# A change to a kernel

A Trainium2 kernel in raw Bass. Each change is traced through the code before it is run; then its result is given, and at the end why.

## The inputs

From the reference program:

~~~python
kernel_name = 'mk_adaln_d2_jaxref_r8_89d2e4'
~~~

The reference program's inputs, by name, type and shape:

~~~text
L0_attn_inputs: float32 [1, 2048, 128]
L0_attn_WQ: float32 [128, 128]
L0_attn_WK: float32 [128, 128]
L0_attn_WV: float32 [128, 128]
L0_ffn_Wr: float32 [128, 16]
L0_ffn_br: float32 [16]
L0_ffn_W1: float32 [16, 128, 512]
L0_ffn_b1: float32 [16, 512]
L0_ffn_W2: float32 [16, 512, 128]
L0_ffn_b2: float32 [16, 128]
L0_c: float32 [1, 128]
L0_wmod: float32 [128, 768]
L1_attn_W_qkvb: float32 [3088, 128]
L1_attn_W_o: float32 [128, 1024]
L1_attn_ln_g: float32 [128]
L1_attn_ln_b: float32 [128]
L1_ffn_gate_w: float32 [128, 16]
L1_ffn_gate_b: float32 [16]
L1_ffn_w1: float32 [16, 128, 176]
L1_ffn_b1: float32 [16, 176]
L1_ffn_w3: float32 [16, 128, 176]
L1_ffn_b3: float32 [16, 176]
L1_ffn_w2: float32 [16, 176, 128]
L1_ffn_b2: float32 [16, 128]
L1_ffn_sw1: float32 [128, 352]
L1_ffn_sb1: float32 [352]
L1_ffn_sw3: float32 [128, 352]
L1_ffn_sb3: float32 [352]
L1_ffn_sw2: float32 [352, 128]
L1_ffn_sb2: float32 [128]
L1_c: float32 [1, 128]
L1_wmod: float32 [128, 768]
~~~

## The kernel

This version passes the check below. Parts that the changes do not touch are left out, as marked.

~~~python
from contextlib import ExitStack
import concourse.bass as bass
from concourse import mybir
ALU = mybir.AluOpType
ACT = mybir.ActivationFunctionType
AX_X = mybir.AxisListType.X
F32 = mybir.dt.float32
BF16 = mybir.dt.bfloat16
I32 = mybir.dt.int32
U32 = mybir.dt.uint32
P = 128
EPS = 1e-5
def after(eng, sem, n):
    if isinstance(n, int) and n <= 0:
        return
    eng.wait_ge(sem, n)
def settle(eng, passed):
    eng.sem_inc(passed, 1)
def run_tiles(eng, n, unroll, work):
    deepest = max(lag for lag, _ in work)
    head = (-(-deepest // unroll) + 1) * unroll
    for s in range(head):
        for lag, stage in work:
            if 0 <= s - lag:
                stage(s - lag, (s - lag) % unroll, (s - lag) // unroll)
    with eng.Fori(head // unroll, n // unroll) as j:
        for u in range(unroll):
            for lag, stage in work:
                stage(unroll * j + (u - lag), (u - lag) % unroll, j + (u - lag) // unroll)
    for s in range(n, n + deepest):
        for lag, stage in work:
            if s - lag < n:
                stage(s - lag, (s - lag) % unroll, (s - lag) // unroll)
def build(nc, x, WQ, WK, WV, Wr0, br0, W1, b1, W2, b2, c01, wmod0, wmod1,
          WqkvbT, WoT, ln_g, ln_b, Wr1, br1, w1, b1e, w3, b3e, w2, b2e,
          sw1, sb1, sw3, sb3, sw2, sb2, out):
    T, D = x.shape
    NT = T // P
    E = Wr0.shape[1]
    H0 = W1.shape[2]
    C0 = H0 // P
    H1 = w1.shape[2]
    K1 = H1 // 2
# ... lines 44 to 51 left out
    TOPK = 2
    NB = 8
    SLOTS = -(-(TOPK * T // P + E - 1) // NB) * NB
# ... lines 55 to 63 left out
    with ExitStack() as ctx:
        def sb(name, shape, dt=F32):
            return ctx.enter_context(nc.sbuf_tensor(name, shape, dt))
        def sem(name):
            return ctx.enter_context(nc.semaphore(name))
# ... lines 69 to 72 left out
        W1s = big[:, 0:E * H0]
        W2s = big[:, E * H0:2 * E * H0]
        o13, o2, ob = 0, 2 * E * H1, 2 * E * H1 + 2 * E * D
        w13s = big[:, o13:o13 + 2 * E * H1]
        w2s = big[0:K1, o2:o2 + 2 * E * D]
        bias_big = sb("bias_big", [P, E * H0])
        b2B = sb("b2B", [P, E * D])
# ... lines 80 to 92 left out
        before = sb("before", [P, P], BF16)
# ... lines 94 to 104 left out
        gB = sb("gB", [P, 2, 2, D])
# ... lines 106 to 110 left out
        gates = sb("gates", [P, 2, NT, 2])
# ... lines 112 to 139 left out
        yg = [big[:, ob + 2 * D * b:ob + 2 * D * (b + 1)] for b in range(4)]
# ... lines 141 to 152 left out
        ld_w0, ld_w1, ld_l1 = sem("ld_experts0"), sem("ld_experts1"), sem("ld_layer1")
# ... lines 154 to 166 left out
                "normed": sem(name + "_normed"),
            }
        def ln_measure(dve, n, src, t, b):
            settle(dve, passed)
            dve.bn_stats(n["stats"][:, b % 2, :], src).then_inc(n["moments"], 1)
            dve.wait_ge(n["moments"], 2 * t + 1)
            settle(dve, passed)
            dve.bn_aggr(n["mv"][:, b, :], n["stats"][:, b % 2, :]).then_inc(n["moments"], 1)
        def ln_deviation(act, n, t, b):
            act.wait_ge(n["moments"], 2 * t + 2)
            act.activation(n["r"][:, b, 0:1], n["mv"][:, b, 1:2], ACT.Ln, bias=eps[:, :]).then_inc(n["rstd"], 1)
            act.wait_ge(n["rstd"], 2 * t + 1)
            act.activation(n["r"][:, b, 1:2], n["r"][:, b, 0:1], ACT.Exp, scale=-0.5).then_inc(n["rstd"], 1)
        def ln_scale(dve, n, src, t, b):
            dve.wait_ge(n["rstd"], 2 * t + 2)
            dve.tensor_scalar(n["xn"][b], src, n["mv"][:, b, 0:1], n["r"][:, b, 1:2],
                              ALU.subtract, ALU.mult).then_inc(n["normed"], 1)
        PICK, RANK, GATE = 10, 4, 4
# ... lines 185 to 206 left out
                "picked": sem(n + "picked"),
                "exps": sem(n + "exps"),
                "rank": sem(n + "rank"),
                "placed": sem(n + "placed"),
# ... lines 211 to 217 left out
        def pe_transpose(pe, r, t, b):
            pe.wait_ge(r["ln"]["normed"], t + 1)
            after(pe, r["h"], t)
            pe.transpose(r["xT_ps"], r["ln"]["xn"][b], ident[:, :]).then_inc(r["xT"], 1)
        def act_modulate(act, r, t, b):
            act.wait_ge(r["xT"], t + 1)
            after(act, r["logits"], t - 1)
            act.activation(r["hb"][:, b % 2, :], r["xT_ps"], ACT.Identity,
                           bias=r["ss"][0], scale=r["ss"][1]).then_inc(r["h"], 1)
        def pe_logits(pe, r, t, b):
            pe.wait_ge(r["h"], t + 1)
            pe.matmul(r["logits_ps"][:, b % 2, :], r["hb"][:, b % 2, :], Wr[:, r["layer"], :],
                      start=True, stop=True).then_inc(r["logits"], 1)
        def dve_pick(dve, r, t, b, q):
# ... lines 232 to 264 left out
        def act_exps(act, r, t, b, q):
            if b % 2 == 0:
                return
            h, g = b // 2, 2 * q + b // 2
            act.wait_ge(r["picked"], PICK * g + 7)
            after(act, r["gated"], GATE * (g - 1))
            act.activation(r["ex"][:, h, :], r["dx"][:, h, :], ACT.Exp).then_inc(r["exps"], 1)
        def pe_rank(pe, r, t, b, q):
            if b % 2 == 0:
                return
            h, g = b // 2, 2 * q + b // 2
            pe.wait_ge(r["picked"], PICK * (g + 1))
            after(pe, r["placed"], RANK * (g - 1) + 2)
            for i in range(2):
                o = r["rank_ps"][:, i, :]
                pe.matmul(o, before[:, :], r["pick"][:, h, i, :], start=True, stop=False)
                if i:
                    pe.matmul(o, ones[:, :], r["pick"][:, h, 0, :], start=False, stop=False)
                pe.matmul(o, ones[:, :], macc[:, r["layer"], 0, :], start=False, stop=False)
                last = pe.matmul(o, ones[:, :], macc[:, r["layer"], 1, :], start=False, stop=True)
            last.then_inc(r["rank"], 1)
        def dve_place(dve, r, t, b, q):
# ... lines 287 to 293 left out
            dve.tensor_tensor(macc[:, r["layer"], :, :], macc[:, r["layer"], :, :], r["pick"][:, h, :, :],
                              ALU.add).then_inc(r["placed"], 1)
            dve.wait_ge(r["placed"], k + 1)
            dve.tensor_tensor(r["sel"][:, h, :, :, :], r["hot"][:, h, :, :, :],
                              r["rk"][:, h, :, :].unsqueeze(2).to_broadcast([P, 2, 2, E]),
                              ALU.mult).then_inc(r["placed"], 1)
# ... lines 300 to 302 left out
            dve.wait_ge(r["placed"], k + 3)
            dve.reduce_sum(r["pf"][:, h, :], r["sel"][:, h, :, :, :].rearrange("p i k e -> p (i k) e"),
                           AX_X).then_inc(r["placed"], 1)
# ... lines 306 to 308 left out
            dve.wait_ge(r["placed"], k + 4)
            dve.tensor_scalar(r["at"][:, h, :], r["pf"][:, h, :], 1.0, None, ALU.mult).then_inc(r["gated"], 1)
            dve.wait_ge(r["gated"], GATE * g + 2)
            dve.tensor_tensor(gates[:, r["layer"], bass.ds(t - 1, 2), :],
                              r["ex"][:, h, 2 * E:2 * E + 4].rearrange("p (i k) -> p i k", i=2),
                              r["se"][:, h, 1, :].unsqueeze(2).to_broadcast([P, 2, 2]),
                              ALU.mult).then_inc(r["gated"], 1)
        def pool_double(pool, r, t, b):
            pool.wait_ge(r["ln"]["normed"], t + 1)
            settle(pool, passed)
            pool.tensor_copy(rows[:, b, 1, 0:D], rows[:, b, 0, 0:D]).then_inc(r["doubled"], 1)
            pool.tensor_copy(rows[:, b, :, D:RW].rearrange("p k a -> p (k a)").bitcast(I32),
                             result_row[:, bass.ds(t, 1), :].rearrange("p a k -> p (a k)")).then_inc(r["doubled"], 1)
        def pool_send(pool, r, t, b, q):
            if b % 2 == 0:
                return
            h, g = b // 2, 2 * q + b // 2
            pool.wait_ge(r["gated"], GATE * g + 3)
            pool.wait_ge(r["doubled"], 2 * t + 2)
            settle(pool, passed)
            for i in range(2):
                for k in range(TOPK):
                    c = 2 * i + k
                    pool.indirect_dma_start(xs[r["layer"]], bass.IndirectOffsetOnAxis(r["at"][:, h, c:c + 1], 0),
                                            rows[:, b - 1 + i, k, :], None).then_inc(r["sent"][h], 16)
        outgoing = [rows[:, b, 0, 0:D] for b in range(4)]
        ln1, ln2, ln3, ln4, ln5 = (layer_norm(f"ln{k}", outgoing if k in (2, 5) else None) for k in range(1, 6))
        small = [bank[:, 6, 2 * E * i:2 * E * (i + 1)].rearrange("p (i e) -> p i e", i=2) for i in range(2)]
        router0 = router(0, ln2, (mcol[:, 0, 2:3], mcol[:, 0, 3:4]), *small,
                         bank[:, 5, 0:P])
        router1 = router(1, ln5, (mcol[:, 1, 2:3], mcol[:, 1, 3:4]), *small,
# ... lines 340 to 343 left out
        routers = [router0, router1]
# ... lines 345 to 353 left out
        e_x = [sem(f"e_x{b}") for b in range(NB)]
        e_y = [sem(f"e_y{b}") for b in range(NB)]
        e_xT, e_xTc, e_h, e_hb, e_hT, e_hTc, e_o, e_yo = (
# ... lines 357 to 363 stand in the diff
        DS = 9
        d_eb = sem("d_exp_beta")
        d_e, d_f, d_qk, d_sum = sem("d_exp"), sem("d_feature"), sem("d_qk"), sem("d_sums")
# ... lines 367 to 369 left out
        g_x, g_st = sem("g_x"), sem("g_stored")
        g_g = [sem(f"g_results{b}") for b in range(4)]
        def zero_rows(eng, l, first, count):
            eng.wait_ge(t_ready, l + 1)
            with eng.Fori(0, count // 4) as j:
                n = [eng.value_load(tbl[0:1, bass.ds(4 * j + (first + i + 2 * P), 1)], min_val=0, max_val=T)
                     for i in range(4)]
# ... lines 377 to 382 stand in the diff
            return xres[:, bass.ds(t * D, D)]
        block = ctx.enter_context(nc.Block())
        @block.sync
        def _(sp):
            sp.dma_start(cT[:, :], c01).then_inc(ld_c, 16)
            sp.dma_start(xres[:, :].rearrange("p (t d) -> p t d", d=D),
                         x.rearrange("(t p) d -> p t d", p=P)).then_inc(ld_x, 16)
            sp.dma_start(wmod[:, 0, :], wmod0).then_inc(ld_c, 16)
            sp.dma_start(wmod[:, 1, :], wmod1).then_inc(ld_c, 16)
            for k, w in enumerate((WQ, WK, WV)):
                sp.dma_start(Wa[:, k, :], w).then_inc(ld_attn, 16)
            for k, (w, b) in enumerate(((Wr0, br0), (Wr1, br1))):
                sp.dma_start(Wr[:, k, :], w).then_inc(ld_router, 16)
                sp.dma_start(brB[:, k, :], all_row(b, E)).then_inc(ld_router, 16)
            sp.dma_start(W1s.rearrange("p (e h) -> p e h", e=E), W1.rearrange("e d h -> d e h")).then_inc(ld_w0, 16)
            sp.dma_start(W2s.rearrange("p (e c d) -> p e c d", e=E, c=C0),
                         W2.rearrange("e (c p) d -> p e c d", p=P)).then_inc(ld_w0, 16)
            sp.dma_start(bias_big[:, :], all_row(b1.rearrange("e h -> (e h)"), E * H0)).then_inc(ld_w0, 16)
            sp.dma_start(b2B[:, :], all_row(b2.rearrange("e d -> (e d)"), E * D)).then_inc(ld_w0, 16)
            sp.dma_start(Wqkvb[:, :], WqkvbT).then_inc(ld_l1, 16)
            sp.dma_start(Wo[:, :, :], WoT.rearrange("(c p) d -> p c d", p=P)).then_inc(ld_l1, 16)
            for k, w in enumerate((ln_g, ln_b)):
                sp.dma_start(lnB[:, k, :], all_row(w, D)).then_inc(ld_l1, 16)
            for k, (w, b) in enumerate(((sw1, sb1), (sw3, sb3))):
                sp.dma_start(sw13[:, k, :], w).then_inc(ld_l1, 16)
                for c, (a, m) in enumerate(SC):
                    sp.dma_start(sb13[0:m, k, c:c + 1], b[a:a + m].rearrange("(p a) -> p a", a=1)).then_inc(ld_l1, 16)
            for c, (a, m) in enumerate(SC):
                sp.dma_start(sw2s[0:m, c, :], sw2[a:a + m, :]).then_inc(ld_l1, 16)
            sp.dma_start(sb2r[:, :], sb2.rearrange("(a n) -> a n", a=1)).then_inc(ld_l1, 16)
            sp.wait_ge(s_consts, 2)
            for l in range(2):
# ... lines 415 to 421 stand in the diff
                def load(t, b, q):
                    row = sp.value_load(tbl[0:1, bass.ds(t, 1)], min_val=0, max_val=ROWS - P)
                    if l or not (isinstance(t, int) and t < NB):
                        sp.wait_ge(e_xT, l * SLOTS + t - NB + 1)
                        settle(sp, passed)
                        sp.wait_ge(e_y[b], 16 * (l * (SLOTS // NB) + q))
                        settle(sp, passed)
                    sp.dma_start(xg[b], xs[l][bass.ds(row, P), :]).then_inc(e_x[b], 16)
# ... lines 430 to 435 stand in the diff
                        settle(sp, passed)
                    sp.dma_start(yg[b], ys[l].rearrange("(n k) d -> n (k d)", k=TOPK)[bass.ds(t * P, P), :]
                                 ).then_inc((d_g, g_g)[l][b], 16)
                    if l and (not isinstance(t, int) or t >= 3):
                        put(t - 3)
                def put(t):
# ... lines 442 to 448 stand in the diff
            sp.wait_ge(g_st, 16 * NT)
        @block.gpsimd
        def _(pool):
# ... lines 452 to 460 left out
            pool.iota(result_row[:, :, :], [[TOPK * P, NT], [1, TOPK]], base=0, channel_multiplier=TOPK)
# ... lines 462 to 482 left out
            def window(t, b, q):
# ... lines 484 to 486 left out
                pool.tensor_copy(hwin[:, b, :], hT[:, bass.ds(t * P, P)]).then_inc(a_win, 1)
            run_tiles(pool, NT, 2, [(2, window)])
            pool.wait_ge(a_kv, NT - 1)
            pool.tensor_copy(hwin[:, 0, 0:2 * BAND], hT[:, T:T + 2 * BAND]).then_inc(a_win, 1)
            def scale_w2(t, b, q):
# ... lines 492 to 501 stand in the diff
                    settle(pool, passed)
                    pool.indirect_dma_start(ys[l], bass.IndirectOffsetOnAxis(xg[b][:, D:RW].bitcast(I32), 0), yo[b], None,
# ... lines 504 to 509 stand in the diff
            def residual(t, b, q):
                pool.wait_ge(ln4["normed"], t + 1)
                pool.tensor_tensor(ya[b], ln4["xn"][b], lnG[:, 0, :], ALU.mult).then_inc(d_y, 1)
                pool.wait_ge(d_y, 3 * t + 1)
# ... lines 514 to 523 stand in the diff
            run_tiles(pool, SLOTS, NB, [(4, scatter_results(1))])
        @block.scalar
        def _(act):
            act.preload_act_table_set("natural_log_exp_and_others")
            act.wait_ge(ld_c, 48)
            act.activation(sc[:, 0, :], cT[:, :], ACT.Exp, scale=-1.0).then_inc(s_silu_act, 1)
            act.wait_ge(s_consts, 3)
            act.wait_ge(s_mod_ready, 1)
            def hidden(t, b, q):
                act.wait_ge(a_xT, t + 1)
                act.activation(hT[:, bass.ds(t * P + BAND, P)], bank[:, b, 0:P], ACT.Identity,
                               bias=mcol[:, 0, 0:1], scale=mcol[:, 0, 1:2],
                               accum_out=hsum[:, bass.ds(t, 1)]).then_inc(a_h, 1)
            def keys(t, b, q):
                act.wait_ge(a_kv, t + 1)
                act.copy(kT[:, bass.ds(t * P + BAND, P)], bank[:, 2 + b, 0:P]).then_inc(a_k, 1)
# ... lines 540 to 556 left out
            run_tiles(act, NT, 4, [(0, queries), (4, lambda t, b, q: act_modulate(act, router0, t, b)), (1, exps),
                                   (2, probs), (3, lambda t, b, q: ln_deviation(act, ln2, t, b)),
                                   (4, lambda t, b, q: act_exps(act, router0, t, b, q))])
            def tokens(l, scale_shift):
                def stage(t, b, q):
                    act.wait_ge(e_xT, l * SLOTS + t + 1)
                    after(act, e_h, l * SLOTS + t - 1)
                    act.activation(xgT[b % 2], bank[:, ends[b % 2], 0:P], ACT.Identity,
                                   bias=scale_shift[0], scale=scale_shift[1]).then_inc(e_xTc, 1)
                return stage
            def relu(t, b, q):
                act.wait_ge(e_hT, t + 1)
                after(act, e_o, t - 1)
# ... lines 570 to 593 stand in the diff
                                   ACT.Relu, scale=-1.0).then_inc(d_e, 1)
# ... lines 595 to 600 stand in the diff
                act.wait_ge(d_eb, 3 * t + 2)
                after(act, d_sum, DS * (t - 1) + 7)
                act.activation(eb[:, 2:4, :], eb[:, 0:2, :], ACT.Exp, scale=-1.0).then_inc(d_eb, 1)
            def values_turned(t, b, q):
                after(act, d_o, t)
                for k in range(2):
                    act.wait_ge(d_vT, 2 * t + k + 1)
                    act.copy(vT[:, k * 512:(k + 1) * 512], bank[:, 4 + k, :]).then_inc(d_vTc, 1)
            def keep(t, b, q):
# ... lines 610 to 621 stand in the diff
                    act.wait_ge(f_h, 2 * (len(SC) * t + c) + 1)
                    after(act, f_g, len(SC) * t)
                    act.activation(shT[c][0:m, :], bank[0:m, c, :], ACT.Silu,
                                   bias=sb13[0:m, 0, c:c + 1]).then_inc(f_a, 1)
            run_tiles(act, T // 512, 1, [(0, shared_silu)])
            def silu(t, b, q):
                act.wait_ge(e_hb, SLOTS + t + 1)
                act.wait_ge(e_hT, SLOTS + t - 1)
                act.activation(act1[b % 2], hb[b % 2][:, 0:H1], ACT.Silu).then_inc(e_silu, 1)
            def act_turned(t, b, q):
                act.wait_ge(e_hT, SLOTS + t + 1)
                act.wait_ge(e_o, SLOTS + t - 1)
                act.copy(hbT[b % 2][0:K1, 0:2 * P], bank[0:K1, 3 + b % 2, 0:2 * P]).then_inc(e_hTc, 1)
            run_tiles(act, SLOTS, NB, [(2, silu), (3, act_turned), (0, tokens(1, router1["ss"]))])
        @block.vector
        def _(dve):
            steps = [0]
            def link(ins):
                steps[0] += 1
                ins.then_inc(s_silu, 1)
                dve.wait_ge(s_silu, steps[0])
# ... lines 643 to 646 left out
            dve.tensor_copy(siluB[:, :, :], sc[:, 3, :].unsqueeze(2).to_broadcast([P, 2, P])).then_inc(s_mod_used, 1)
# ... lines 648 to 660 left out
            dve.tensor_tensor(Wa[:, 2, :], Wa[:, 2, :], gB[:, 0, 0, :], ALU.mult).then_inc(s_mod_ready, 1)
            dve.wait_ge(ld_x, 16)
            dve.wait_ge(s_consts, 3)
            def values(t, b, q):
                dve.wait_ge(a_kv, t + 1)
                dve.tensor_copy(V[:, bass.ds(t * D, D)], bank[:, 4 + b, 0:D]).then_inc(a_v, 1)
            run_tiles(dve, NT, 2, [(1, lambda t, b, q: ln_scale(dve, ln1, xt(t), t, b)), (4, values),
                                   (0, lambda t, b, q: ln_measure(dve, ln1, xt(t), t, b))])
            dve.wait_ge(a_kv, NT + 1)
            dve.tensor_copy(V[0:2 * BAND, NT * D:(NT + 1) * D], bank[0:2 * BAND, 4, 0:D]).then_inc(a_v, 1)
            dve.wait_ge(a_h, NT)
            dve.reduce_sum(st6[:, 0, 0:1], hsum[:, :], AX_X).then_inc(a_hs, 1)
            dve.wait_ge(a_hs, 1)
            dve.tensor_copy(hsumB[:, :], st6[:, 0, 0:1].to_broadcast([P, P])).then_inc(a_hs, 1)
# ... lines 675 to 677 left out
            def masked(t, b, q):
# ... lines 679 to 681 left out
                dve.tensor_tensor_reduce(sm[:, b % 2, :], bank[:, 1 + b % 2, 0:WIN], band[:, :],
                                         float(D) ** -0.5, 0.0, ALU.mult, ALU.max, st6[:, 0, b:b + 1]).then_inc(b_sm, 1)
                dve.wait_ge(b_sm, t + 1)
                dve.tensor_scalar(st6[:, 1, b:b + 1], st6[:, 0, b:b + 1], -1.0, None, ALU.mult).then_inc(b_nm, 1)
            def excess(t, b, q):
# ... lines 687 to 689 left out
                dve.scalar_tensor_tensor(st6[:, 4, b:b + 1], st6[:, 3, b:b + 1], float(T - WIN), st6[:, 2, b:b + 1],
                                         ALU.mult, ALU.add).then_inc(b_pp, 1)
                dve.wait_ge(b_pp, 3 * t + 2)
                dve.reciprocal(st6[:, 5, b:b + 1], st6[:, 4, b:b + 1]).then_inc(b_pp, 1)
            def attended(t, b, q):
                dve.wait_ge(b_o, t + 1)
                dve.wait_ge(b_pp, 3 * t + 3)
                dve.scalar_tensor_tensor(ao[:, :], vtot[:, :], st6[:, 3, b:b + 1], bank[:, 4, 0:D],
                                         ALU.mult, ALU.add).then_inc(b_ao, 1)
                dve.wait_ge(b_ao, t + 1)
                dve.scalar_tensor_tensor(xt(t), ao[:, :], st6[:, 5, b:b + 1], xt(t), ALU.mult, ALU.add).then_inc(b_x, 1)
            def measure2(t, b, q):
                dve.wait_ge(b_x, t + 1)
                ln_measure(dve, ln2, xt(t), t, b)
            def norm2(t, b, q):
                wait_rows_sent(dve, router0, t, b)
                ln_scale(dve, ln2, xt(t), t, b)
# ... lines 707 to 714 stand in the diff
                def step(k, ins):
                    ins.then_inc(t_dve, 1)
                    dve.wait_ge(t_dve, k0 + k)
                dve.wait_ge(t_cnt, l + 1)
                step(1, dve.tensor_scalar(tiles_int[:, 0, :], bank[0:E, 0, 0:P], float(P - 1), None, ALU.add))
# ... lines 720 to 724 left out
                step(6, dve.tensor_tensor(cumt[:, 2, :], cumt[:, 0, :], cumt[:, 1, :], ALU.mult))
                step(7, dve.reduce_sum(sl[:, 0:1], cumt[:, 1, :], AX_X))
                step(8, dve.reduce_max(sl[:, 1:2], cumt[:, 2, :], AX_X))
                step(9, dve.tensor_scalar(sl[:, 2:3], sl[:, 1:2], slot_id[:, :], -float(P), ALU.subtract, ALU.mult))
# ... lines 729 to 737 left out
            def biased(l, width):
                def stage(t, b, q):
                    e = expert_of(dve, t)
                    dve.wait_ge(e_h, l * SLOTS + t + 1)
                    after(dve, e_hT, t - 1) if l == 0 else after(dve, e_act, t - 1)
                    dve.tensor_tensor(hb[b % 2][:, 0:width], bank[:, 1 + b % 2, 0:width],
                                      bias_big[:, bass.ds(e * width, width)], ALU.add).then_inc(e_hb, 1)
                return stage
            def result(l):
                def stage(t, b, q):
                    e = expert_of(dve, t)
                    dve.wait_ge(e_o, l * SLOTS + t + 1)
                    if l or not (isinstance(t, int) and t < NB):
                        dve.wait_ge(e_y[b], 16 * (l * (SLOTS // NB) + q))
                    dve.tensor_tensor(yo[b], bank[:, 5 + b % 2, 0:D], b2B[:, bass.ds(e * D, D)],
# ... lines 753 to 758 stand in the diff
                link(dve.tensor_tensor(lnG[:, k, :], lnB[:, k, :], gB[:, 1, 0, :], ALU.mult))
# ... lines 760 to 774 stand in the diff
                    dve.scalar_tensor_tensor(ef[:, k * HD:(k + 1) * HD],
                                             bank[:, 2 * k:2 * k + 2, :].rearrange("p a n -> p (a n)"), 0.0,
                                             ef[:, k * HD:(k + 1) * HD], ALU.max, ALU.add).then_inc(d_f, 1)
                return stage
            def feature_sums(t, b, q):
                dve.wait_ge(d_f, 2 * t + 2)
                dve.reduce_sum(qk_sums[:, :, :], ef.rearrange("p (k h d) -> p k h d", k=2, h=NH), AX_X).then_inc(d_sum, 1)
            def coefficients(t, b, q):
# ... lines 783 to 786 left out
                dve.tensor_tensor(sums[:, 1, :], qk_sums[:, 0, :], qk_sums[:, 1, :], ALU.mult).then_inc(d_sum, 1)
# ... lines 788 to 794 left out
                dve.scalar_tensor_tensor(sums[:, 4, :], sums[:, 0, :], float(DH) ** -0.5, sums[:, 3, :],
                                         ALU.mult, ALU.mult).then_inc(d_sum, 1)
                dve.wait_ge(d_sum, k0 + 6)
                dve.tensor_tensor(sums[:, 5, :], sums[:, 4, :], eb[:, 2, :], ALU.mult).then_inc(d_sum, 1)
            def weighted(t, b, q):
                k0 = DS * t
                dve.wait_ge(d_sum, k0 + 7)
                dve.wait_ge(d_v, t + 1)
                after(dve, d_vT, 2 * t)
                for k in range(2):
                    n = NH // 2
                    dve.tensor_tensor(vc[:, k * 512:(k + 1) * 512].rearrange("p (h d) -> p h d", h=n),
                                      bank[:, 4 + k, :].rearrange("p (h d) -> p h d", h=n),
                                      sums[:, 5, k * n:(k + 1) * n].unsqueeze(2).to_broadcast([P, n, DH]),
                                      ALU.mult).then_inc(d_sum, 1)
            def measure4(t, b, q):
                dve.wait_ge(d_o, t + 1)
                ln_measure(dve, ln4, attn1, t, b)
            def scale4(t, b, q):
                after(dve, d_y, 3 * (t - 2) + 1)
                ln_scale(dve, ln4, attn1, t, b)
            def measure5(t, b, q):
                dve.wait_ge(d_y, 3 * t + 3)
                ln_measure(dve, ln5, xt(t), t, b)
            def norm5(t, b, q):
# ... lines 820 to 830 stand in the diff
                    dve.wait_ge(f_h, 2 * (len(SC) * t + c) + 2)
                    dve.wait_ge(f_a, len(SC) * t + c + 1)
                    after(dve, f_o, t)
                    dve.scalar_tensor_tensor(shT[len(SC) + c][0:m, :], bank[0:m, 3 + c, :], sb13[0:m, 1, c:c + 1],
                                             shT[c][0:m, :], ALU.add, ALU.mult).then_inc(f_g, 1)
                dve.wait_ge(f_o, t + 1)
                xi = xres[:, bass.ds(t * 512, 512)]
                dve.tensor_tensor(xi, xi, bank[:, 6, :], ALU.add).then_inc(f_x, 1)
            run_tiles(dve, T // 512, 1, [(0, shared)])
# ... lines 840 to 850 stand in the diff
            pe.wait_ge(ld_c, 48)
            for l in range(2):
                for k in range(2):
# ... lines 854 to 863 left out
            def turn(t, b, q):
                pe.wait_ge(ln1["normed"], t + 1)
# ... lines 866 to 875 left out
            pe.wait_ge(a_win, NT + 1)
            pe.wait_ge(a_v, NT - 1)
# ... lines 878 to 881 left out
            pe.wait_ge(a_k, NT)
            pe.wait_ge(a_v, NT + 1)
# ... lines 884 to 910 left out
            def slot_counts(l):
                r = routers[l]
                pe.wait_ge(r["placed"], RANK * (NT // 2))
# ... lines 914 to 927 left out
            def slot_turn(l):
                def stage(t, b, q):
                    pe.wait_ge(e_x[b], 16 * (l * (SLOTS // NB) + q + 1))
                    after(pe, e_xTc, l * SLOTS + t - 1)
                    pe.transpose(bank[:, ends[b % 2], 0:P], xg[b][:, 0:D], ident[:, :]).then_inc(e_xT, 1)
                return stage
            def slot_hidden(l, w, width):
                def stage(t, b, q):
                    e = expert_of(t)
                    pe.wait_ge(e_xTc, l * SLOTS + t + 1)
                    after(pe, e_hb, l * SLOTS + t - 1)
                    pe.matmul(bank[:, 1 + b % 2, 0:width], xgT[b % 2], w[:, bass.ds(e * width, width)],
                              start=True, stop=True).then_inc(e_h, 1)
                return stage
            def slot_turn_hidden(t, b, q):
# ... lines 943 to 947 left out
            def slot_out(t, b, q):
                e = expert_of(t)
                pe.wait_ge(e_hTc, t + 1)
                after(pe, e_yo, t - 1)
                for c in range(C0):
                    last = pe.matmul(bank[:, 5 + b % 2, 0:D], hbT[b % 2][:, c * P:(c + 1) * P],
                                     W2s[:, bass.ds(e * H0 + c * D, D)], start=(c == 0), stop=(c == C0 - 1))
# ... lines 955 to 962 stand in the diff
                pe.wait_ge(ln3["normed"], t + 1)
                after(pe, d_h, t)
                after(pe, d_eb, 3 * t)
                pe.transpose(turned1, ln3["xn"][b], ident[:, :]).then_inc(d_xT, 1)
            def project(k, s):
                def stage(t, b, q):
                    pe.wait_ge(d_h, t + 1)
                    after(pe, d_f, 2 * (t - 1) + k + 1) if k < 2 else after(pe, d_vTc, 2 * t)
                    for i in range(2):
                        last = pe.matmul(bank[:, 2 * k + i, :], h3T[b], Wqkvb[:, k * HD + i * 512:k * HD + (i + 1) * 512],
                                         start=True, stop=True)
                    last.then_inc(s, 1)
                return stage
            def project_beta(t, b, q):
                pe.matmul(beta, h3T[b], Wqkvb[:, 3 * HD:3 * HD + NH], start=True, stop=True).then_inc(d_b, 1)
            def turn_values(t, b, q):
                pe.wait_ge(d_sum, DS * (t + 1))
                for k in range(2):
                    for c in range(4):
                        last = pe.transpose(bank[:, 4 + k, c * P:(c + 1) * P], vc[:, (4 * k + c) * P:(4 * k + c + 1) * P],
                                            ident[:, :])
# ... lines 984 to 1001 stand in the diff
                for c, (a, m) in enumerate(SC):
                    after(pe, f_g, len(SC) * t)
                    for k in range(2):
                        pe.matmul(bank[0:m, 3 * k + c, :], sw13[:, k, a:a + m], hT[:, bass.ds(t * 512, 512)],
                                  start=True, stop=True).then_inc(f_h, 1)
            def shared_out(t, b, q):
                pe.wait_ge(f_g, len(SC) * (t + 1))
                after(pe, f_x, t)
                for i in range(4):
                    o = bank[:, 6, i * D:(i + 1) * D]
                    pe.matmul(o, onerow[:, :], sb2r[:, :], start=True, stop=False)
                    for c, (a, m) in enumerate(SC):
# ... lines 1014 to 1018 left out
            def slot_turn_act(t, b, q):
                pe.wait_ge(e_act, t + 1)
                after(pe, e_hTc, SLOTS + t - 1)
                for c in range(2):
                    last = pe.transpose(bank[0:K1, 3 + b % 2, c * P:(c + 1) * P], act1[b % 2][:, c * K1:(c + 1) * K1],
                                        ident[:, :])
                last.then_inc(e_hT, 1)
            def slot_out1(t, b, q):
                e = expert_of(t)
                pe.wait_ge(e_hTc, SLOTS + t + 1)
                after(pe, e_yo, SLOTS + t - 1)
                for c in range(2):
# ... lines 1031 to 1040 stand in the diff
    from concourse.bass_utils import run_bass_kernel_spmd
    a = {k: np.ascontiguousarray(v) for k, v in inputs.items()}
    T, D = a["L0_attn_inputs"].shape[1:]
    NH, DH = 16, 64
# ... lines 1045 to 1070 left out
~~~

## The check

Each version is built for the chip and then run in the instruction-level simulator with its race detector on. The run must end, and the outputs must be finite and agree with the reference within bounds. A version can fail by a data race, a semaphore race, a deadlock, NaN or inf, wrong values, a read of memory that it has not written, or a refusal by the build. The simulator fills memory that was never written with NaN and refuses most reads of bytes that still belong to an earlier tile.

## Change 1, to the kernel above

~~~diff
--- before.py
+++ after.py
@@ -357,7 +357,7 @@
             sem("e_xT"), sem("e_xTc"), sem("e_hidden"), sem("e_hb"), sem("e_hT"), sem("e_hTc"),
             sem("e_out"), sem("e_yo"))
         e_silu, e_act = sem("e_silu"), sem("e_act")
-        d_x = sem("d_x")
+        d_x, d_gy = sem("d_x"), sem("d_gated_results")
         d_g = [sem(f"d_results{b}") for b in range(4)]
         w2_scaled, w2_steps = sem("w2_scaled"), sem("w2_steps")
         d_xT, d_h, d_q, d_k, d_v, d_b = sem("d_xT"), sem("d_h"), sem("d_q"), sem("d_k"), sem("d_v"), sem("d_beta")
@@ -377,6 +377,16 @@
                 for i in range(4):
                     eng.dma_start(xs[l][bass.ds(4 * REGION * j + n[i] + (first + i) * REGION, P), :],
                                   zeros[:, :]).then_inc(z_sent, 16)
+        def combine(eng, layer, gathered, signal, k):
+            def stage(t, b, q):
+                if k == 0:
+                    eng.wait_ge(gathered[b], 16 * (q + 1))
+                else:
+                    eng.wait_ge(signal, 2 * t + 1)
+                g = gates[:, layer, bass.ds(t, 1), :].rearrange("p a k -> p (a k)")
+                eng.scalar_tensor_tensor(xt(t), yg[b][:, k * D:(k + 1) * D], g[:, k:k + 1], xt(t),
+                                         ALU.mult, ALU.add).then_inc(signal, 1)
+            return stage
         def all_row(ap, n):
             return ap.rearrange("(a n) -> a n", a=1).to_broadcast([P, n])
         def xt(t):
@@ -415,7 +425,7 @@
                 sp.dma_start(xs[l][DUMMY:ROWS, :].rearrange("(k p) d -> p k d", p=P),
                              zeros[:, :].unsqueeze(1).to_broadcast([P, SPARE, RW])).then_inc(z_sent, 16)
             for l in range(2):
-                zero_rows(sp, l, 0, E // 2)
+                zero_rows(sp, l, 0, (E // 2, E)[l])
                 sp.wait_ge(z_sent, 32 + 16 * E * (l + 1))
                 for h in range(2):
                     sp.wait_ge(routers[l]["sent"][h], 16 * NT)
@@ -430,6 +440,18 @@
                 run_tiles(sp, SLOTS, NB, [(0, load)])
                 for b in range(NB):
                     sp.wait_ge(e_y[b], 16 * (l + 1) * (SLOTS // NB))
+                def weights1(t, b, q):
+                    e = bass.ds(t, 1)
+                    w13v = w13s.rearrange("p (e k h) -> p e k h", e=E, k=2)
+                    bv = bias_big[:, 0:2 * E * H1].rearrange("p (e k h) -> p e k h", e=E, k=2)
+                    for k, (w, bias) in enumerate(((w1, b1e), (w3, b3e))):
+                        sp.dma_start(w13v[:, e, k, :], w[e, :, :].rearrange("e d h -> d e h")).then_inc(ld_w1, 16)
+                        sp.dma_start(bv[:, e, k, :], bias[e, :].rearrange("(a e) h -> a e h", a=1)
+                                     .to_broadcast([P, 1, H1])).then_inc(ld_w1, 16)
+                    sp.dma_start(w2s.rearrange("p (e c d) -> p e c d", e=E, c=2)[:, e, :, :],
+                                 w2[e, :, :].rearrange("e (c p) d -> p e c d", p=K1)).then_inc(ld_w1, 16)
+                    sp.dma_start(b2B[:, :].rearrange("p (e d) -> p e d", e=E)[:, e, :],
+                                 b2e[e, :].rearrange("(a e) d -> a e d", a=1).to_broadcast([P, 1, D])).then_inc(ld_w1, 16)
                 def results(t, b, q):
                     if not (isinstance(t, int) and t < 4):
                         sp.wait_ge((d_x, g_x)[l], 2 * (t - 3))
@@ -442,7 +464,12 @@
                     sp.wait_ge(g_x, 2 * t + 2)
                     settle(sp, passed)
                     sp.dma_start(out[bass.ds(t * P, P), :], xt(t)).then_inc(g_st, 16)
-                run_tiles(sp, NT, 4, [(0, results)])
+                if l == 0:
+                    sp.wait_ge(e_o, SLOTS)
+                    sp.wait_ge(e_yo, SLOTS)
+                    run_tiles(sp, NT, 4, [(0, results), (2, weights1)])
+                else:
+                    run_tiles(sp, NT, 4, [(0, results)])
                 if l:
                     for t in range(NT - 3, NT):
                         put(t)
@@ -492,10 +519,10 @@
                 w = W2s[:, bass.ds(t * H0, H0)].rearrange("p (c d) -> p c d", c=C0)
                 pool.tensor_tensor(w, w, gB[:, 0, 1, :].unsqueeze(1).to_broadcast([P, C0, D]),
                                    ALU.mult).then_inc(w2_scaled, 1)
-            assert E == NT
+            run_tiles(pool, NT, 4, [(4, lambda t, b, q: pool_double(pool, router0, t, b)),
+                                    (4, lambda t, b, q: pool_send(pool, router0, t, b, q))])
             pool.wait_ge(ld_w0, 64)
-            run_tiles(pool, NT, 4, [(4, lambda t, b, q: pool_double(pool, router0, t, b)), (0, scale_w2),
-                                    (4, lambda t, b, q: pool_send(pool, router0, t, b, q))])
+            run_tiles(pool, E, 4, [(0, scale_w2)])
             def scatter_results(l):
                 def stage(t, b, q):
                     pool.wait_ge(e_yo, l * SLOTS + t + 1)
@@ -504,6 +531,11 @@
                                             bounds_check=TOPK * T - 1, oob_is_err=False).then_inc(e_y[b], 16)
                 return stage
             run_tiles(pool, SLOTS, NB, [(4, scatter_results(0))])
+            def add_results(t, b, q):
+                for k in range(TOPK):
+                    pool.wait_ge(d_gy, 2 * t + k + 1)
+                    after(pool, d_x, 2 * t + k)
+                    pool.tensor_tensor(xt(t), xt(t), yg[b][:, k * D:(k + 1) * D], ALU.add).then_inc(d_x, 1)
             def product(t, b, q):
                 pool.wait_ge(d_f, 2 * t + 2)
                 pool.tensor_tensor(rf[:, 0:HD], ef[:, 0:HD], ef[:, HD:2 * HD], ALU.mult).then_inc(d_qk, 1)
@@ -514,10 +546,10 @@
                 pool.tensor_tensor(ya[b], ya[b], lnG[:, 1, :], ALU.add).then_inc(d_y, 1)
                 pool.wait_ge(d_y, 3 * t + 2)
                 pool.tensor_tensor(xt(t), xt(t), ya[b], ALU.add).then_inc(d_y, 1)
-            run_tiles(pool, NT, 4, [(4, residual), (2, product),
-                                    (5, lambda t, b, q: pool_double(pool, router1, t, b)),
-                                    (5, lambda t, b, q: pool_send(pool, router1, t, b, q))])
-            pool.wait_ge(ld_w1, 96)
+            run_tiles(pool, NT, 4, [(7, lambda t, b, q: pool_send(pool, router1, t, b, q)),
+                                    (5, lambda t, b, q: pool_double(pool, router1, t, b)), (2, product), (3, residual),
+                                    (0, add_results)])
+            pool.wait_ge(ld_w1, 96 * E)
             w = w2s.rearrange("p (e d) -> p e d", d=D)
             pool.tensor_tensor(w, w, gB[0:K1, 1, 1, :].unsqueeze(1).to_broadcast([K1, 2 * E, D]),
                                ALU.mult).then_inc(w2_scaled, 1)
@@ -570,24 +602,19 @@
                 act.activation(hbT[b % 2], bank[:, 3 + b % 2, :], ACT.Relu).then_inc(e_hTc, 1)
             zero_rows(act, 0, E // 2, E // 2)
             run_tiles(act, SLOTS, NB, [(2, relu), (0, tokens(0, router0["ss"]))])
-            act.wait_ge(e_o, SLOTS)
-            act.wait_ge(e_yo, SLOTS)
-            w13v = w13s.rearrange("p (e k h) -> p e k h", e=E, k=2)
-            bv = bias_big[:, 0:2 * E * H1].rearrange("p (e k h) -> p e k h", e=E, k=2)
-            for k, (w, b) in enumerate(((w1, b1e), (w3, b3e))):
-                act.dma_start(w13v[:, :, k, :], w.rearrange("e d h -> d e h")).then_inc(ld_w1, 16)
-                act.dma_start(bv[:, :, k, :], b.rearrange("(a e) h -> a e h", a=1)
-                              .to_broadcast([P, E, H1])).then_inc(ld_w1, 16)
-            act.dma_start(w2s.rearrange("p (e c d) -> p e c d", e=E, c=2),
-                          w2.rearrange("e (c p) d -> p e c d", p=K1)).then_inc(ld_w1, 16)
-            act.dma_start(b2B[:, :], all_row(b2e.rearrange("e d -> (e d)"), E * D)).then_inc(ld_w1, 16)
+            def gate_results(t, b, q):
+                act.wait_ge(d_g[b], 16 * (q + 1))
+                for k in range(TOPK):
+                    y = yg[b][:, k * D:(k + 1) * D]
+                    g = gates[:, 0, bass.ds(t, 1), :].rearrange("p a k -> p (a k)")[:, k:k + 1]
+                    act.activation(y, y, ACT.Copy, scale=g).then_inc(d_gy, 1)
             def hidden1(t, b, q):
                 act.wait_ge(d_xT, t + 1)
                 after(act, d_o, t - 3)
                 act.activation(h3T[b], turned1, ACT.Identity,
                                bias=mcol[:, 1, 0:1], scale=mcol[:, 1, 1:2]).then_inc(d_h, 1)
-            def feature_parts(t, b, q):
-                for k, (ready, bk) in enumerate(((d_q, 0), (d_k, 2))):
+            def feature_parts(k, ready, bk):
+                def stage(t, b, q):
                     act.wait_ge(ready, t + 1)
                     after(act, d_sum, DS * (t - 1) + 2)
                     act.activation(rf[:, k * HD:(k + 1) * HD], bank[:, bk:bk + 2, :].rearrange("p a n -> p (a n)"),
@@ -595,6 +622,8 @@
                     act.wait_ge(d_e, 4 * t + 2 * k + 1)
                     act.activation(ef[:, k * HD:(k + 1) * HD], rf[:, k * HD:(k + 1) * HD], ACT.Exp,
                                    scale=-1.0).then_inc(d_e, 1)
+                return stage
+            def beta_parts(t, b, q):
                 act.wait_ge(d_b, t + 1)
                 act.activation(eb[:, 0, :], beta, ACT.Relu, scale=-1.0).then_inc(d_eb, 1)
                 act.activation(eb[:, 1, :], beta, ACT.Abs).then_inc(d_eb, 1)
@@ -610,12 +639,11 @@
                 act.wait_ge(router1["h"], t + 1)
                 act.copy(hT[:, bass.ds(t * P, P)], router1["hb"][:, b % 2, :]).then_inc(f_in, 1)
             run_tiles(act, NT, 4, [
-                (3, values_turned), (1, lambda t, b, q: ln_deviation(act, ln3, t, b)),
-                (4, lambda t, b, q: ln_deviation(act, ln5, t, b)), (2, feature_parts),
-                (5, lambda t, b, q: act_modulate(act, router1, t, b)), (5, keep), (1, hidden1),
-                (5, lambda t, b, q: act_exps(act, router1, t, b, q)),
-                (3, lambda t, b, q: ln_deviation(act, ln4, t, b))])
-            zero_rows(act, 1, E // 2, E // 2)
+                (2, feature_parts(0, d_q, 0)), (4, lambda t, b, q: ln_deviation(act, ln5, t, b)),
+                (1, lambda t, b, q: ln_deviation(act, ln3, t, b)), (3, values_turned),
+                (2, feature_parts(1, d_k, 2)), (2, beta_parts), (3, lambda t, b, q: ln_deviation(act, ln4, t, b)),
+                (6, lambda t, b, q: act_exps(act, router1, t, b, q)), (1, hidden1),
+                (5, lambda t, b, q: act_modulate(act, router1, t, b)), (5, keep), (0, gate_results)])
             act.preload_act_table_set("silu_and_others")
             def shared_silu(t, b, q):
                 for c, (a, m) in enumerate(SC):
@@ -707,8 +735,6 @@
             run_tiles(dve, NT, 4, [(4, norm2), (2, excess), (1, masked), (3, attended),
                                    (4, lambda t, b, q: dve_pick(dve, router0, t, b, q)), (3, measure2),
                                    (4, lambda t, b, q: dve_place(dve, router0, t, b, q))])
-            link(dve.tensor_tensor(b2B[:, :].rearrange("p (e d) -> p e d", e=E), b2B[:, :].rearrange("p (e d) -> p e d", e=E),
-                                   gB[:, 0, 1, :].unsqueeze(1).to_broadcast([P, E, D]), ALU.mult))
             def slot_table(l):
                 r = routers[l]
                 k0 = 11 * l
@@ -753,6 +779,8 @@
                                       ALU.add).then_inc(e_yo, 1)
                 return stage
             dve.wait_ge(ld_w0, 64)
+            link(dve.tensor_tensor(b2B[:, :].rearrange("p (e d) -> p e d", e=E), b2B[:, :].rearrange("p (e d) -> p e d", e=E),
+                                   gB[:, 0, 1, :].unsqueeze(1).to_broadcast([P, E, D]), ALU.mult))
             run_tiles(dve, SLOTS, NB, [(1, biased(0, H0)), (3, result(0))])
             dve.wait_ge(ld_l1, 16 * (4 + 2 * (1 + len(SC)) + len(SC) + 1))
             for k in range(2):
@@ -760,15 +788,9 @@
             for c, (a, m) in enumerate(SC):
                 link(dve.tensor_tensor(sw2s[0:m, c, :], sw2s[0:m, c, :], gB[0:m, 1, 1, :], ALU.mult))
             link(dve.tensor_tensor(sb2r[:, :], sb2r[:, :], gB[0:1, 1, 1, :], ALU.mult))
-            def combine(layer, gathered, signal):
-                def stage(t, b, q):
-                    dve.wait_ge(gathered[b], 16 * (q + 1))
-                    g = gates[:, layer, bass.ds(t, 1), :].rearrange("p a k -> p (a k)")
-                    for k in range(TOPK):
-                        dve.scalar_tensor_tensor(xt(t), yg[b][:, k * D:(k + 1) * D], g[:, k:k + 1], xt(t),
-                                                 ALU.mult, ALU.add).then_inc(signal, 1)
-                        dve.wait_ge(signal, 2 * t + k + 1)
-                return stage
+            def measure3(t, b, q):
+                dve.wait_ge(d_x, 2 * t + 2)
+                ln_measure(dve, ln3, xt(t), t, b)
             def feature(k):
                 def stage(t, b, q):
                     dve.wait_ge(d_e, 4 * t + 2 * k + 2)
@@ -820,11 +842,10 @@
                 wait_rows_sent(dve, router1, t, b)
                 ln_scale(dve, ln5, xt(t), t, b)
             run_tiles(dve, NT, 4, [
-                (5, norm5), (1, combine(0, d_g, d_x)), (1, lambda t, b, q: ln_measure(dve, ln3, xt(t), t, b)),
-                (4, measure5), (2, feature(0)), (1, lambda t, b, q: ln_scale(dve, ln3, xt(t), t, b)),
-                (2, feature(1)), (2, feature_sums),
-                (5, lambda t, b, q: dve_pick(dve, router1, t, b, q)), (2, coefficients),
-                (5, lambda t, b, q: dve_place(dve, router1, t, b, q)), (2, weighted), (3, measure4), (3, scale4)])
+                (4, measure5), (1, measure3), (7, lambda t, b, q: dve_place(dve, router1, t, b, q)),
+                (6, lambda t, b, q: dve_pick(dve, router1, t, b, q)), (5, norm5), (2, feature(0)),
+                (1, lambda t, b, q: ln_scale(dve, ln3, xt(t), t, b)), (2, feature(1)), (2, feature_sums),
+                (3, measure4), (2, coefficients), (3, scale4), (2, weighted)])
             slot_table(1)
             def shared(t, b, q):
                 for c, (a, m) in enumerate(SC):
@@ -840,11 +861,11 @@
             def gated(t, b, q):
                 dve.wait_ge(e_silu, t + 1)
                 dve.tensor_tensor(act1[b % 2], act1[b % 2], hb[b % 2][:, H1:2 * H1], ALU.mult).then_inc(e_act, 1)
-            dve.wait_ge(ld_w1, 96)
+            dve.wait_ge(ld_w1, 96 * E)
             link(dve.tensor_tensor(b2B[:, :].rearrange("p (e d) -> p e d", e=E), b2B[:, :].rearrange("p (e d) -> p e d", e=E),
                                    gB[:, 1, 1, :].unsqueeze(1).to_broadcast([P, E, D]), ALU.mult))
             run_tiles(dve, SLOTS, NB, [(1, biased(1, 2 * H1)), (2, gated), (4, result(1))])
-            run_tiles(dve, NT, 4, [(0, combine(1, g_g, g_x))])
+            run_tiles(dve, NT, 4, [(0, combine(dve, 1, g_g, g_x, 0)), (0, combine(dve, 1, g_g, g_x, 1))])
         @block.tensor
         def _(pe):
             pe.wait_ge(s_mod_used, 1)
@@ -955,8 +976,8 @@
                 last.then_inc(e_o, 1)
             pe.wait_ge(ld_w0, 64)
             pe.wait_ge(w2_scaled, E)
-            run_tiles(pe, SLOTS, NB, [(1, slot_hidden(0, W1s, H0)), (2, slot_turn_hidden), (3, slot_out),
-                                      (0, slot_turn(0))])
+            run_tiles(pe, SLOTS, NB, [(1, slot_hidden(0, W1s, H0)), (0, slot_turn(0)), (2, slot_turn_hidden),
+                                      (3, slot_out)])
             pe.wait_ge(e_yo, SLOTS)
             pe.wait_ge(ld_l1, 16 * (4 + 2 * (1 + len(SC)) + len(SC) + 1))
             def turn1(t, b, q):
@@ -984,18 +1005,23 @@
                     last.then_inc(d_vT, 1)
             def attn_out(t, b, q):
                 pe.wait_ge(d_vTc, 2 * t + 2)
-                if b % 2 == 1 and not (isinstance(t, int) and t < 3):
-                    pe.wait_ge(router1["placed"], RANK * (2 * q + (b - 3) // 2) + 1)
+                if b % 2 == 0:
+                    if not (isinstance(t, int) and t < 4):
+                        pe.wait_ge(router1["picked"], PICK * (2 * q + b // 2 - 2) + 1)
+                elif not (isinstance(t, int) and t < 5):
+                    pe.wait_ge(router1["placed"], RANK * (2 * q + (b - 5) // 2) + 1)
                 pe.matmul(attn1, h3T[b], ident[:, :], start=True, stop=False)
                 for c in range(HD // P):
                     last = pe.matmul(attn1, vT[:, c * P:(c + 1) * P], Wo[:, c, :],
                                      start=False, stop=(c == HD // P - 1))
                 last.then_inc(d_o, 1)
-            run_tiles(pe, NT, 4, [(3, turn_values), (2, project(0, d_q)),
-                                  (5, lambda t, b, q: pe_transpose(pe, router1, t, b)), (2, project(1, d_k)),
-                                  (2, project_beta), (5, lambda t, b, q: pe_logits(pe, router1, t, b)), (1, turn1),
-                                  (2, project(2, d_v)), (5, lambda t, b, q: pe_rank(pe, router1, t, b, q)),
-                                  (3, attn_out)])
+            def router_turn1(t, b, q):
+                pe.wait_ge(ln4["normed"], min(t + 3, NT) if isinstance(t, int) else t + 3)
+                pe_transpose(pe, router1, t, b)
+            run_tiles(pe, NT, 4, [(2, project(0, d_q)), (3, turn_values), (2, project(1, d_k)), (3, attn_out),
+                                  (2, project(2, d_v)), (2, project_beta), (1, turn1), (5, router_turn1),
+                                  (5, lambda t, b, q: pe_logits(pe, router1, t, b)),
+                                  (6, lambda t, b, q: pe_rank(pe, router1, t, b, q))])
             slot_counts(1)
             pe.wait_ge(f_in, NT)
             def shared_hidden(t, b, q):
@@ -1031,10 +1057,10 @@
                     last = pe.matmul(bank[:, 5 + b % 2, 0:D], hbT[b % 2][0:K1, c * P:(c + 1) * P],
                                      w2s[:, bass.ds(e * 2 * D + c * D, D)], start=(c == 0), stop=(c == 1))
                 last.then_inc(e_o, 1)
-            pe.wait_ge(ld_w1, 96)
+            pe.wait_ge(ld_w1, 96 * E)
             pe.wait_ge(w2_scaled, E + 1)
-            run_tiles(pe, SLOTS, NB, [(1, slot_hidden(1, w13s, 2 * H1)), (3, slot_turn_act), (4, slot_out1),
-                                      (0, slot_turn(1))])
+            run_tiles(pe, SLOTS, NB, [(1, slot_hidden(1, w13s, 2 * H1)), (0, slot_turn(1)), (3, slot_turn_act),
+                                      (4, slot_out1)])
 def kernel(**inputs):
     import numpy as np
     import concourse.bacc as bacc
~~~

### Trace

1. Hunks in order.
   - New semaphore `d_gy`.
   - `combine` hoisted with `eng` and `k`.
   - SP zeroes `E` regions for layer 1.
   - `weights1` on SP loads `w13s`, `w2s`, `bias_big`, `b2B` at lag 2, six DMAs per expert on `ld_w1`.
   - Pool: `scale_w2` gets its own loop, `add_results` is new, lags change.
   - ACT: bulk weight loads and their waits go, `gate_results` is new, `feature_parts` is split.
   - DVE: the `b2B` scaling moves, `measure3` replaces the layer 0 combine, stages are reordered.
   - PE: layer 1 stages reordered, new waits in `attn_out` and `router_turn1`; the slot loops are reordered.

2. Does `weights1` cover every expert? It runs for t in 0..NT-1 and indexes e = t. The removed `assert E == NT` held in the passing build, so E equals NT. Each trip adds 6 × 16 = 96, giving 96·E, which pool, DVE and PE wait for.

3. May SP overwrite old weights? `W1s`, `W2s`, `bias_big` and `b2B` are last read by layer 0 matmuls, `biased(0)` and `result(0)`. SP waits for `e_y`, `e_o` SLOTS and `e_yo` SLOTS before the loop. `yg` starts at `ob = 2*E*H1 + 2*E*D`, past `w13s` and `w2s`, so gathers and weight loads do not overlap.

4. Zeroing: layer 0 gives E/2 on SP plus E/2 on ACT, layer 1 gives E on SP. The wait `32 + 16 * E * (l + 1)` is met both times; `first`=0 with `count`=E covers regions 0..E-1.

5. `yg` hand-over. SP gathers t into `yg[b]`, ACT waits `d_g[b]` 16(q+1) and scales in place, adding 2 to `d_gy`; pool waits 2t+k+1, adds into `xt(t)` and raises `d_x`. For t=4, SP waits `d_x` 2, which is both adds of tile 0. At t=NT-1 it waits 2(NT-4), tile NT-5. Each semaphore has a single source per slot, so no foreign increment can meet a wait.

6. Does ACT see `gates` written? The write is the last `gated` increment, while `pool_send` waits only for GATE·g+3. Later on the same DVE queue, strict FIFO as the Trainium skill states, `result(0)` raises `e_yo`; the scatter, `e_y`, gather and `d_g` follow. That chain reaches ACT. The per-partition `scale` operand on a Copy matches the skill's description of ACTIVATE scale; the builder's own handling of Copy is not shown.

7. `xt(t)` on pool: k=1 waits `d_x` 2t+1, its own first add. `measure3` waits 2t+2. `residual(t)` waits `ln4["normed"]`, raised on DVE after `ln_scale` of ln3 has read the tile. Nothing else touches it in between.

8. Removed ACT waits on `e_o` and `e_yo`: ACT's first writes in the new loop follow `d_g`, `d_xT` or `d_q`. `d_g` follows all `e_y`, and PE passes `e_yo` before layer 1. Scratch reuse is therefore still ordered.

9. Moved `b2B` scaling: it now follows `dve.wait_ge(ld_w0, 64)`, which covers the fourth load, and still precedes `result(0)`; `link` waits for it. `scale_w2` follows pool's `ld_w0` wait and gives E increments; PE waits for E.

10. Deadlock at a middle step s. PE issues project 0 (s-2), turn_values (s-3), project 1, attn_out (s-3), project 2, beta, turn1 (s-1), router_turn1 (s-5).
    - `router_turn1` waits ln4 normed s-2, thus `scale4(s-3)` on DVE in the same step.
    - Before that DVE needs `place(s-7)` and `pick(s-6)` (PE step s-1), features (ACT from projects 0 and 1), `measure4` (attn_out) and `coefficients` (`beta_parts` and pool `product`).
    - ACT's ln4 deviation stands behind `beta_parts`, needing `project_beta`, which PE issues before `router_turn1`.
    - `measure3(s-1)` needs pool step s-1 and ACT step s-1, both ended by then. No cycle.

11. New `attn_out` waits against bank 6, where `small` puts logits and ranks; the banks of `attn1` and router 1's `xT_ps` are in left-out lines.
    - t=4, s=7: logits 0 and 1 have been issued (steps 5 and 6); the wait is PICK·0+1, the first pick step.
    - t=5, s=8: rank of tile 1 was issued at step 7; the wait is RANK·0+1.
    - General even t: logits reached t-3, pair t/2-2, as waited. General odd t: rank reached t-4, pair (t-5)/2, as waited. Smaller t have nothing earlier to protect.

12. Tail, when `attn_out` has ended: at s=NT+3, can logits of NT-2 overwrite slot 0 while `pick` reads pair NT-4, NT-3? `pe_transpose` waits for ln5 normed NT-1. DVE issues `dve_pick` (lag 6) before `norm5` (lag 5) in that step, so FIFO completion closes this. At s=NT+4 `dve_place(NT-3)` likewise precedes `norm5(NT-1)`. `min(t + 3, NT)` keeps the last ln4 waits reachable.

13. Early attn1 reuse: `router_turn1` starts only at s=5. `attn_out(1)` at s=4 needs `d_vTc` 4, hence `turn_values(1)`, hence `weighted(1)` on DVE, which follows `scale4(0)` in step 3. Ordered.

14. Router buffers and rows: send of an odd tile t is at pool step t+7, `dve_place` is at DVE step t+7, and `norm5(t+3)`, which calls `wait_rows_sent` before reusing rows, is at t+8. `pool_double` follows `normed`. The body of `wait_rows_sent` is left out, but its tile arguments are unchanged.
    - `pick` of pair g is at 2g+7, `place` at 2g+8, `pick` of g+2 at 2g+11, so the two `h` slots suffice.

15. `rf`, `ef`: `feature_parts` keeps the `d_e` counts 4t+2k+1 in order k=0, 1, and its `d_sum` wait. `turn1` waits `d_eb` 3t, so beta of the former tile has been read.

16. Slot loops: layer 0 and 1 `slot_turn(s)` moves earlier but waits only for `e_x`, raised by SP's `load(s)`, whose own waits are for earlier steps, and for `e_xTc` s-1, raised by earlier steps. Last combine: k=0 waits the gather, k=1 waits `g_x` 2t+1; `put` waits 2t+2. The counts match.

17. No fault follows from the printed lines. The riskiest access is `router_turn1`/`pe_logits` in the shared router bank, closed by the `ln4["normed"]` wait and the DVE order of `dve_pick` before `norm5`. A pass is expected, with residual doubt over left-out bank assignments and the Copy scale operand.

Verdict before the run: it passes the check (chance of passing: 80 in 100).

### Result

The version passed the check.

## Why change 1 passed

A near version failed with a data race:

~~~text
RaceCondition: Single-core race (core 0)
READ(b2B) without proper synchronization with prior op WRITE(b2B) that updates ld_experts0 to 64, but this READ only waited on ld_experts0 >= 0. The prior op is SDMA packets on HWDGE queue of SP (qSPDynamicHW) engines 0,1,2,3,4,5,6,7,8,9,10,11,12,13,14,15 (#13 on engine 0).
Prior Instruction I-66 :  SP DMACopy out=[dt.float32@b2B_set:[[2048, 128], [1, 2048]]] in=[dt.float32@in_b2_set:[[0, 128], [1, 2048]]] queue=qSPDynamicHW mode=Copy oob_is_err=True cce_op=AluOpType.bypass single_packet=False ant_dge_precooked=True  update:S[ld_experts0]+=16
[cut]
~~~

From that version to this one:

~~~diff
--- before.py
+++ after.py
@@ -736,6 +736,4 @@
                                    (4, lambda t, b, q: dve_pick(dve, router0, t, b, q)), (3, measure2),
                                    (4, lambda t, b, q: dve_place(dve, router0, t, b, q))])
-            link(dve.tensor_tensor(b2B[:, :].rearrange("p (e d) -> p e d", e=E), b2B[:, :].rearrange("p (e d) -> p e d", e=E),
-                                   gB[:, 0, 1, :].unsqueeze(1).to_broadcast([P, E, D]), ALU.mult))
             def slot_table(l):
                 r = routers[l]
@@ -782,4 +780,6 @@
                 return stage
             dve.wait_ge(ld_w0, 64)
+            link(dve.tensor_tensor(b2B[:, :].rearrange("p (e d) -> p e d", e=E), b2B[:, :].rearrange("p (e d) -> p e d", e=E),
+                                   gB[:, 0, 1, :].unsqueeze(1).to_broadcast([P, E, D]), ALU.mult))
             run_tiles(dve, SLOTS, NB, [(1, biased(0, H0)), (3, result(0))])
             dve.wait_ge(ld_l1, 16 * (4 + 2 * (1 + len(SC)) + len(SC) + 1))
~~~

The weakest place is the in-place scaling of `b2B` by `gB[:, 0, 1, :]`. SP loads `b2B` as the fourth `ld_w0` DMA, so only 64 (4 × 16) shows that it has landed. In the passing version the `link` follows `dve.wait_ge(ld_w0, 64)` and precedes `result(0)`.

In the kernel before the change, the same `link` stood above that wait. Pool there waited `ld_w0` 64 before its `pool_double`/`pool_send` loop. DVE depends on those sends through `wait_rows_sent` in `norm2` (body left out), which likely carried the order to DVE. The change moves Pool's wait behind the send loop, so that cover goes.

The near version left the `link` in the old place. Its message names `READ(b2B)` against the SP `DMACopy` that brings `ld_experts0` to 64, with the reader having waited only for `>= 0`. The differing lines are just that `link`, moved below the wait.

The deciding rule comes from the code and the message, and agrees with the Trainium skill's DMA page: only the full increment shows that the data has landed. Scaling a buffer still being filled would be a hazard on a chip too; not run.

The trace in hindsight. The forecast was right. Step 9 decides it: the scaling now follows the `ld_w0` wait "which covers the fourth load", recounted as 4 × 16 = 64. It does not say that Pool's moved wait is what made the old place unsafe, and step 17 names the router bank as riskiest instead. Step 11's bank assignments, step 14's `wait_rows_sent` and step 6's Copy with a `scale` operand rested on left-out lines or unseen builder behaviour; the simulator pass settles the build's acceptance of that Copy and shows no bank race there, but nothing about the chip.

To carry over. When a wait for a load is moved later on one engine, look for accesses on other engines that were ordered behind that load only through work following the wait, and check that each now has its own wait or is still ordered behind the load through other work.
